# A change to a kernel

A Trainium2 kernel in raw Bass. Each change is traced through the code before it is run; then its result is given, and at the end why.

## The inputs

From the reference program:

~~~python
kernel_name = 'mk_conv_preact_d2_conv_nchw384_r4_25cd39'
_drawn_inputs = setup_inputs
def setup_inputs(seed: int=0):
    np.random.seed(seed)
    _w = jnp.asarray
    def _rec_inputs():
        import jax
        import jax.numpy as jnp
        _gk = jax.random.key(seed)
        x = -0.0002221 + 1 * jax.random.normal(jax.random.fold_in(_gk, 1), (16, 96, 16, 16), jnp.float32)
        return x
    x = _rec_inputs()
    def _L0_conv_setup():
        import jax, jax.numpy as jnp
        import numpy as np
        from jax import lax
        NUM_HEADS = 8
        EPS = 1e-12
        def _l2norm(t):
            n = jnp.sqrt(jnp.sum(t * t, axis=-1, keepdims=True))
            return t / jnp.maximum(n, EPS)
        key = jax.random.key(seed)
        k1, k2, k3, k4 = jax.random.split(key, 4)
        b, c, h, w = (16, 96, 16, 16)
        x = jax.random.normal(k1, (b, c, h, w), dtype=jnp.float32)
        w_qkv = jax.random.normal(k2, (3 * c, c), dtype=jnp.float32) * (1.0 / np.sqrt(c))
        w_dw = jax.random.normal(k3, (3 * c, 1, 3, 3), dtype=jnp.float32) * (1.0 / 3.0)
        w_proj = jax.random.normal(k4, (c, c), dtype=jnp.float32) * (1.0 / np.sqrt(c))
        temperature = jnp.ones((1, NUM_HEADS, 1, 1), dtype=jnp.float32)
        return {'x': x, 'w_qkv': w_qkv, 'w_dw': w_dw, 'w_proj': w_proj, 'temperature': temperature}
    _L0_conv_all = _L0_conv_setup()
    _L0_conv_in = {k: v for k, v in _L0_conv_all.items() if k in ('w_qkv', 'w_dw', 'w_proj', 'temperature')}
    del _L0_conv_all
    def _L1_conv_setup():
        import jax, jax.numpy as jnp
        import numpy as np
        B, C, H, W = (32, 96, 28, 28)
        E, HID, K = (4, 96, 2)
        key = jax.random.key(seed)
        ks = jax.random.split(key, 5)
        x = jax.random.normal(ks[0], (B, C, H, W), jnp.float32)
        gate_w = jax.random.normal(ks[1], (C, E), jnp.float32) * 0.02
        gate_b = jnp.zeros((E,), jnp.float32)
        w1 = jax.random.normal(ks[2], (E, HID, C), jnp.float32) * 0.02
        b1 = jnp.zeros((E, HID), jnp.float32)
        w2 = jax.random.normal(ks[3], (E, C, HID), jnp.float32) * 0.02
        b2 = jnp.zeros((E, C), jnp.float32)
        return {'x': x, 'gate_w': gate_w, 'gate_b': gate_b, 'w1': w1, 'b1': b1, 'w2': w2, 'b2': b2}
    _L1_conv_all = _L1_conv_setup()
    _L1_conv_in = {k: v for k, v in _L1_conv_all.items() if k in ('gate_w', 'gate_b', 'w1', 'b1', 'w2', 'b2')}
    del _L1_conv_all
    return {'x': x, 'L0_conv_w_qkv': _L0_conv_in['w_qkv'], 'L0_conv_w_dw': _L0_conv_in['w_dw'], 'L0_conv_w_proj': _L0_conv_in['w_proj'], 'L0_conv_temperature': _L0_conv_in['temperature'], 'L1_conv_gate_w': _L1_conv_in['gate_w'], 'L1_conv_gate_b': _L1_conv_in['gate_b'], 'L1_conv_w1': _L1_conv_in['w1'], 'L1_conv_b1': _L1_conv_in['b1'], 'L1_conv_w2': _L1_conv_in['w2'], 'L1_conv_b2': _L1_conv_in['b2']}
def setup_inputs(seed=0):
    import zlib
    import numpy as np
    out = dict(_drawn_inputs(seed))
    spreads = {'L0_conv_temperature': (1.0, 0.6),
     'L1_conv_gate_b': (0.0, 0.8),
     'L1_conv_b1': (0.0, 0.335),
     'L1_conv_b2': (0.0, 0.1)}
    factors = {'L1_conv_gate_w': 8.0}
    for name, (base, spread) in spreads.items():
        noise = np.random.default_rng([zlib.crc32(name.encode()), seed]).standard_normal(out[name].shape)
        drawn = base * np.exp(spread * noise) if base else spread * noise
        out[name] = jnp.asarray(drawn.astype(out[name].dtype))
    for name, factor in factors.items():
        out[name] = (out[name] * factor).astype(out[name].dtype)
    return out
~~~

## The kernel

This version passes the check below. Parts that the changes do not touch are left out, as marked.

~~~python
from contextlib import ExitStack
import concourse.bass as bass
from concourse import mybir
ALU = mybir.AluOpType
ACT = mybir.ActivationFunctionType
AX = mybir.AxisListType
F32 = mybir.dt.float32
F16 = mybir.dt.float16
BF16 = mybir.dt.bfloat16
B, C, H, W = 16, 96, 16, 16
HW = H * W
PAIRS = B // 2
# ... lines 13 to 23 left out
L2_EPS = 1e-12
X_SCALE = 16.0
W_SCALE = 16.0
TINY = 1e-20
U = 3
CT = 16
VP = W + 1
VLEN = H * VP
PACKS = 6
NT = PAIRS * TILES
CHUNKS = [(0, 4), (4, PAIRS)]
HT = PAIRS * MT
CHAIN_COLS = [(0, 2), (2, 6), (6, 10), (10, 12), (12, 20), (20, 24), (24, 26), (26, 30), (30, 32)]
TURN_CHAIN = {0: 1, 1: 2, 3: 3, 4: 4, 6: 5, 7: 6}
# ... lines 38 to 45 stand in the diff
_at = 0
for _n, _w in CONSTS:
    CONST_AT[_n] = (_at, _at + _w)
    _at += _w
CONST_W = _at
def build(nc, x, w_qkv, w_dw, w_proj, temperature, gate_w, gate_b, w1, b1, w2, b2, consts, out):
    ctx = ExitStack()
    with ctx:
        def sb(name, shape, dt=F32):
            return ctx.enter_context(nc.sbuf_tensor(name, shape, dt))
        def sem(name):
            return ctx.enter_context(nc.semaphore(name))
        cst = sb("cst", [128, CONST_W])
        def const(name, parts):
# ... lines 60 to 111 left out
        x_a = [sb(f"x_a{p}", [128, *grid], F16) for p in range(2)]
        x_b = [sb(f"x_b{p}", [128, *grid], F16) for p in range(2)]
        x_c = [sb(f"x_c{p}", [C, *grid[1:]], F16) for p in range(2)]
        x_lo = [sb(f"x_lo{p}", [C, *grid], F16) for p in range(2)]
# ... lines 116 to 236 left out
        hi_ready = sem("hi_ready")
        lo_mid = sem("lo_mid")
        lo_ready = sem("lo_ready")
        packed = [sem(f"packed{p}") for p in range(2)]
# ... lines 241 to 272 left out
        logit_free = sem("logit_free")
# ... lines 274 to 293 left out
        b2_ready = sem("b2_ready")
        x1_biased = sem("x1_biased")
        second_done = sem("second_done")
        mixed_done = sem("mixed_done")
        y_done = sem("y_done")
        y_taken = sem("y_taken")
        stored = [sem(f"stored{p}") for p in range(2)]
        x_dram = x.rearrange("(i b) c h w -> i c b (h w)", b=2)
        out_dram = out.rearrange("(i b) c h w -> i c b (h w)", b=2)
        def wait(eng, s, value):
            if value > 0:
                eng.wait_ge(s, value)
        def chunk(c):
            return slice(CHUNKS[c][0] * TILES, CHUNKS[c][1] * TILES)
# ... lines 308 to 314 stand in the diff
            return sum(taps_of(k) for k in range(i))
        def ones_before(i):
            return sum(1 for k in ONE_TAP if k < i)
        def tap_columns(t):
            at = QK * (t % 2)
            return slice(at, at + QK)
        def bank_taps(g):
            return slice(2 * g, min(2 * g + 2, TAPS))
        def bank_view(g):
            n = 1 if g == 4 else 2
            return wc_ps[g][0:C, 0:n * QK].rearrange("p (t o) -> p t o", t=n)
        def inner(t, dx):
            return t[0:C, dx, :, 1:H + 1, :]
        def window(t, half, dy):
            r = 8 * half + dy
            return t[:, r:r + 8, :].rearrange("c h w -> c (h w)")
        def v_window(dy, dx):
            at = (1 + dy) * VP + 1 + dx
            return v_ps[0:C, :].rearrange("c (b s) -> c b s", b=2)[:, :, at:at + VLEN]
        def by_dve(h):
            return sum(1 for n in RELU_DVE if n <= h)
        def wait_hidden_taken(eng, h):
            if h in RELU_DVE:
                eng.wait_ge(hid_by_dve, by_dve(h))
            else:
                eng.wait_ge(hid_by_act, h + 1 - by_dve(h))
        block = ctx.enter_context(nc.Block())
        @block.sync
        def _(eng):
            def load(i):
                eng.dma_start(x_sb[:, i, :].rearrange("c (b t) -> c b t", b=2), x_dram[i]).then_inc(in_x[i], 16)
            def pack(i):
# ... lines 347 to 359 stand in the diff
            load(1)
            load(2)
            for dst, src in ((wproj_sb[:, :], w_proj), (gate_w_sb[:, :], gate_w),
                             (w1_sb[:, :, :], w1.rearrange("e d c -> (e d) c")
                              .rearrange("(m p) c -> p m c", p=128)),
                             (w2_sb[:, :].rearrange("p (e d) -> p e d", e=EXPERTS), w2.rearrange("e o d -> o e d")),
                             (b2_sb[:, :], b2),
                             (gate_b_sb[:, :], gate_b.unsqueeze(0).broadcast_to([128, EXPERTS])),
                             (temp_all[:, :], temperature.rearrange("a h b c -> a (h b c)").broadcast_to([C, HEADS]))):
# ... lines 369 to 383 stand in the diff
                eng.wait_ge(y_taken, i + 1)
                eng.dma_start(out_dram[i], out_sb[i % 2][:, :].rearrange("c (b t) -> c b t", b=2))\
                   .then_inc(stored[i % 2], 16)
            for b in range(2):
                eng.wait_ge(y_taken, PAIRS + b)
                eng.dma_start(out_dram[PAIRS - 1][:, b, :], out_sb[1][:, b * HW:(b + 1) * HW]).then_inc(stored[1], 16)
            eng.wait_ge(stored[0], 16 * PAIRS // 2)
            eng.wait_ge(stored[1], 16 * (PAIRS // 2 + 1))
        @block.scalar
        def _(eng):
            eng.dma_start(cst[:, :], consts).then_inc(in_c, 16)
            def copy_proj():
                eng.wait_ge(proj_T, 1)
                eng.copy(wprojT[:, :], out_ps[0:C, 0:C]).then_inc(proj_set, 1)
# ... lines 398 to 405 left out
            def last_taps(first, last):
                eng.wait_ge(dw_set, 1)
                for t in range(first, last):
# ... lines 409 to 441 left out
            def square_dev(k):
                lo, hi = CHAIN_COLS[k]
                eng.wait_ge(mean_ready, k + 1)
                eng.activation(dev2[:, lo:hi], norm_ps[k][0:C, DEVI + lo:DEVI + hi], ACT.Square).then_inc(dev_ready, 1)
            def normalise(i):
# ... lines 447 to 458 left out
                eng.copy(inner(x_a[p], 1), src).then_inc(hi_mid, 1)
            def normalise_first():
                eng.wait_ge(norm_done, 1)
                eng.wait_ge(pads_set, 1)
                for b in range(2):
# ... lines 464 to 467 left out
                    eng.copy(inner(x_a[0], 1)[:, b], src).then_inc(hi_mid, 1)
            def shift_high_second():
                src = xs[0][:, HW:T].rearrange("c (h w) -> c h w", w=W)
                eng.copy(inner(x_a[0], 0)[:, 1, :, 1:W], src[:, :, 0:W - 1])
                eng.copy(inner(x_a[0], 2)[:, 1, :, 0:W - 1], src[:, :, 1:W]).then_inc(hi_ready, 1)
            def shift_high(i):
                p = i % 2
                src = xs[p][:, :].rearrange("c (b h w) -> c b h w", b=2, w=W)
                eng.copy(inner(x_a[p], 0)[:, :, :, 1:W], src[:, :, :, 0:W - 1])
                eng.copy(inner(x_a[p], 2)[:, :, :, 0:W - 1], src[:, :, :, 1:W]).then_inc(hi_ready, 1)
            def shift_low(i):
                p = i % 2
                eng.wait_ge(lo_mid, i + 2)
                src = inner(x_lo[p], 1)
                eng.copy(inner(x_lo[p], 0)[:, :, :, 1:W], src[:, :, :, 0:W - 1])
                eng.copy(inner(x_lo[p], 2)[:, :, :, 0:W - 1], src[:, :, :, 1:W]).then_inc(lo_ready, 1)
            def heads_exp(a):
                eng.wait_ge(max_ready, a + 1)
                for b in range(2):
                    e = eng.activation(sc_exp[:, b, :], sc_qk[:, b, :], ACT.Exp, bias=neg_max[:, b:b + 1],
                                       accum_out=sc_sum[:, b:b + 1])
                e.then_inc(exp_ready, 1)
            def take_mix(a):
                eng.wait_ge(mix_done, a + 1)
                wait(eng, out_done, a)
                eng.copy(mix_sb[:, :, :], mix_ps[0:C, 0:QK].rearrange("p (b o) -> p b o", b=2)).then_inc(mix_ready, 1)
            def normalise2(i):
                at = 16 + 2 * i
                eng.wait_ge(norm_done, Y_CHAIN[i] + 1)
                wait(eng, gate_done, i - 3)
                wait(eng, xn2_lo_ready, i - 3)
                for b in range(2):
                    a = eng.activation(xn2[i % 4][:, b * HW:(b + 1) * HW], x_sb[:, i, b * HW:(b + 1) * HW],
                                       ACT.Identity, scale=rstd[:, at + b:at + b + 1], bias=shift[:, at + b:at + b + 1])
                    if i == PAIRS - 1 and b == 0:
                        a.then_inc(xn2_half, 1)
                a.then_inc(xn2_ready, 1)
# ... lines 505 to 507 left out
            def relu(h):
                m, n = h // MT, h % MT
                eng.wait_ge(hid_done, h + 1)
                eng.activation(hidden[:, m, n, :], hid_ps[h % 4], ACT.Relu, bias=b1_scaled[:, n:n + 1])\
                   .then_inc(hid_by_act, 1)
# ... lines 513 to 516 left out
            def gate_exps(c):
                eng.wait_ge(g_in_ready, c + 1)
                eng.activation(g_exp[:, chunk(c), :], g_in[:, chunk(c), :], ACT.Exp).then_inc(g_exp_ready, 1)
            def top_exps(c):
                eng.wait_ge(top_diff_ready, c + 1)
                eng.activation(top_exp[:, chunk(c)], top_diff[:, chunk(c)], ACT.Exp).then_inc(top_exp_ready, 1)
# ... lines 523 to 534 left out
            square_dev(0)
# ... lines 536 to 542 left out
            for i in range(PAIRS):
# ... lines 544 to 546 left out
                if i in ONE_TAP:
# ... lines 548 to 550 left out
                if i == 0:
                    square_dev(TURN_CHAIN[i])
                if i + 1 < PAIRS:
                    normalise(i + 1)
                if i >= 2:
                    take_mix(i - 2)
                if i > 0 and i in TURN_CHAIN:
                    square_dev(TURN_CHAIN[i])
# ... lines 559 to 562 left out
                if i >= 5:
                    normalise2(i - 5)
                    high_xn2(i - 5)
                if i == PAIRS - 1:
                    normalise2(3)
                    high_xn2(3)
                if 1 <= i < PAIRS - 1:
                    heads_exp(i - 1)
                if i == 1:
                    copy_proj()
                if i == 5:
                    copy_w1()
                if i == 6:
                    copy_w2()
            take_qk(7, 1)
            heads_exp(6)
            relu(0)
            normalise2(4)
# ... lines 581 to 610 stand in the diff
            eng.wait_ge(bias_done, 1)
# ... lines 612 to 623 stand in the diff
        @block.gpsimd
        def _(eng):
            eng.memset(minus_half[:, :], -0.5).then_inc(ones_set, 1)
            for p in range(2):
                for t in (x_a[p], x_lo[p]):
                    for row in (0, H + 1):
                        eng.memset(t[0:C, :, :, row, :], 0.0)
                    eng.memset(inner(t, 0)[:, :, :, 0:1], 0.0)
                    z = eng.memset(inner(t, 2)[:, :, :, W - 1:W], 0.0)
                z.then_inc(pads_set, 1)
            eng.memset(ones[:, :], 1.0).then_inc(ones_set, 1)
            eng.memset(ones_bf[:, :], 1.0).then_inc(ones_bf_set, 1)
            eng.memset(beaten[:, :, :], 0.0).then_inc(beaten_zero, 1)
            def low_first():
                for b in range(2):
                    eng.wait_ge(hi_mid, b + 1)
                    eng.tensor_tensor(inner(x_lo[0], 1)[:, b], xs[0][:, b * HW:(b + 1) * HW].rearrange("c (h w) -> c h w", w=W),
                                      inner(x_a[0], 1)[:, b], ALU.subtract).then_inc(lo_mid, 1)
            def low_parts(i):
# ... lines 643 to 645 left out
                eng.tensor_tensor(inner(x_lo[p], 1), xs[p][:, :].rearrange("c (b h w) -> c b h w", b=2, w=W),
                                  inner(x_a[p], 1), ALU.subtract).then_inc(lo_mid, 1)
# ... lines 648 to 674 left out
            for i in range(1, PAIRS):
# ... lines 676 to 678 left out
                if i - 1 in ONE_TAP:
# ... lines 680 to 697 left out
        def _(eng):
# ... lines 699 to 703 left out
            def turn_taps(first, last):
                for t in range(first, last):
# ... lines 706 to 714 left out
            def prepare_w1():
                eng.wait_ge(w1_step, 5)
                eng.wait_ge(mix_ready, 4)
                for m in range(MT):
                    mm = eng.transpose(mix_ps[0:C, m * 128:(m + 1) * 128], w1_scaled[:, m, :], const("ident", 128))
                mm.then_inc(w1_T, 1)
            def prepare_w2():
                eng.wait_ge(mix_ready, 5)
                for m in range(MT):
                    mm = eng.transpose(mix_ps[:, C * m:C * (m + 1)], w2_sb[:, m * 128:(m + 1) * 128],
                                       const("ident", C)[:, 0:C])
                mm.then_inc(w2_T, 1)
            def conv_taps(i, n, first, last):
                p, b, half = i % 2, n // 2, n % 2
# ... lines 729 to 735 stand in the diff
                    for t in range(first, last):
                        dy, dx = t // 3, t % 3
                        if i == 0 and n == 0 and t % 2 == 0:
                            eng.wait_ge(wc_hi_set, t // 2 + 1)
                            eng.wait_ge(wc_lo_set, t // 2 + 1)
                        hi, lo = (window(x[p][0:C, dx, b], half, dy) for x in (x_a, x_lo))
                        eng.matmul(to, hi, w_a[0:C, t, :], start=(t == 0), stop=False, skip_group_check=True)
                        eng.matmul(to, hi, w_b[0:C, t, :], start=False, stop=False, skip_group_check=True)
# ... lines 744 to 752 stand in the diff
                        eng.matmul(to, window(x_a[p][:, dx, b], half, dy), w_a[:, t, :], start=(t == 0), stop=False,
                                   skip_group_check=True)
                        mm = eng.matmul(to, window(x_b[p][:, dx, b], half, dy), w_b[:, t, :], start=False,
                                        stop=False, skip_group_check=True)
                        if dx == 2:
                            mm = eng.matmul(to, window(x_c[p][:, b], half, dy), w_c[:, dy, :], start=False,
                                            stop=(t == TAPS - 1), skip_group_check=True)
                if last == TAPS:
                    mm.then_inc(tile_done, 1)
            def keep_warm(n, to=qk_ps[0]):
                for _ in range(n):
                    eng.matmul(to[:, 0:128], ones[:, :], ones[:, :], start=True, stop=True)
            def norm_means(k, gates):
                lo, hi = CHAIN_COLS[k]
                eng.wait_ge(mv_ready, k + 1)
                if k < 8:
                    wait(eng, norm_done, k)
                    wait(eng, logit_free, gates)
# ... lines 771 to 777 left out
            def norm_vars(k):
                lo, hi = CHAIN_COLS[k]
                eng.wait_ge(vd_ready, k + 1)
                eng.matmul(norm_ps[k][0:C, VAR + lo:VAR + hi], const("avg", C), var_dev[:, lo:hi], start=True, stop=True)\
                   .then_inc(var_ready, 1)
            def project_v(i, images=(0, 1)):
# ... lines 784 to 791 left out
                for b in images:
                    to = v_bank[b][0:C, VP:VP + VLEN].rearrange("c (h w) -> c h w", w=VP)[:, :, 1:VP]
                    for n, (wt, xt) in enumerate(((wv_hi, x_a), (wv_lo, x_a), (wv_hi, x_lo))):
# ... lines 795 to 809 left out
                    for b in range(2):
                        at = SQ + 2 * kind + b
                        mm = eng.matmul(sc_ps[0:C, at:at + copies], sq_sum[:, b, kind * C:(kind + 1) * C],
                                        ones[:, 0:copies], start=True, stop=True)
                mm.then_inc(gram_done, 1)
            def spread_rk(a):
                eng.wait_ge(diag_ready, a + 1)
                eng.matmul(sc_ps[0:C, RK:RK + 2 * D], const("head", C), k_diag[:, :, :].rearrange("p b e -> p (b e)"),
                           start=True, stop=True).then_inc(rk_done, 1)
            def mix_heads(a):
                eng.wait_ge(attn_ready, a + 1)
                if a == 0:
                    eng.wait_ge(proj_set, 1)
                if a == 4:
# ... lines 824 to 831 stand in the diff
            def apply_mix(a):
                eng.wait_ge(mix_ready, a + 1)
                if a in ONE_TAP:
                    eng.wait_ge(v_done, ones_before(a) + 1)
                else:
                    eng.wait_ge(tap_done, taps_before(a + 1))
                wait(eng, x1_done, a)
                for b in range(2):
                    mm = eng.matmul(out_ps[0:C, b * HW:(b + 1) * HW], mix_sb[:, b, :],
                                    v_acc[a % 3][:, b, :].rearrange("c (h w) -> c h w", w=VP)[:, :, 0:W],
                                    start=True, stop=True)
                mm.then_inc(out_done, 1)
            def gate(p, chains, mixes, copies=1):
                if p < PAIRS - 1:
                    eng.wait_ge(xn2_ready, p + 1)
                else:
                    eng.wait_ge(xn2_half, 1)
                wait(eng, logit_free, min(p, 5))
                if p < 3:
                    eng.wait_ge(norm_done, chains)
                else:
                    eng.wait_ge(mix_ready, mixes)
                for t in range(TILES):
                    if p == PAIRS - 1 and t == TILES // 2:
                        eng.wait_ge(xn2_ready, p + 1)
                    at = QK + 16 * (p - 3) + 4 * t
                    to = small_ps[:, 96 + 16 * p + 4 * t:96 + 16 * p + 4 * t + EXPERTS * copies] if p < 3 else \
                        mix_ps[:, at:at + EXPERTS * copies]
                    mm = eng.matmul(to, xn2[p % 4][:, t * 128:(t + 1) * 128],
                                    gate_w_sb[:, :].unsqueeze(1).broadcast_to([C, copies, EXPERTS]), start=True, stop=True)
                mm.then_inc(gate_done, 1)
            def first(h):
                m, n = h // MT, h % MT
                if h >= 4:
                    wait_hidden_taken(eng, h - 4)
                elif h < 2:
                    eng.wait_ge(qk_taken, 2 * PAIRS - 1 + h)
                else:
                    eng.wait_ge(tap_done, taps_before(PAIRS))
                    wait(eng, v_one_set, ones_before(PAIRS))
                if n == 0:
                    eng.wait_ge(xn2_lo_ready, m + 1)
                to = hid_ps[h % 4]
                eng.matmul(to, w1_hi[:, n, :], xn2_hi[:, m, :], start=True, stop=False)
                eng.matmul(to, w1_lo[:, n, :], xn2_hi[:, m, :], start=False, stop=False)
                eng.matmul(to, w1_hi[:, n, :], xn2_lo[:, m, :], start=False, stop=True).then_inc(hid_done, 1)
            norm_means(0, 0)
            norm_vars(0)
# ... lines 880 to 893 left out
            for i in range(PAIRS):
# ... lines 895 to 897 left out
                if i >= 2:
                    mix_heads(i - 2)
# ... lines 900 to 903 left out
                if i == 0:
                    conv_taps(i, 1, 0, 3)
                    norm_vars(TURN_CHAIN[i])
# ... lines 907 to 910 left out
                if i >= 2:
                    apply_mix(i - 2)
                if i > 0 and i in TURN_CHAIN:
                    norm_vars(TURN_CHAIN[i])
# ... lines 915 to 920 left out
                    prepare_w2()
                conv_taps(i, 3, 0, 3)
                if i >= 1:
                    spread_rk(i - 1)
                conv_taps(i, 3, 3, TAPS)
                if i in (5, 6):
                    gate(i - 5, {5: 5, 6: 6}[i], 0)
                if i == 0:
                    keep_warm(4, mix_ps)
                if i + 1 < PAIRS:
                    project_v(i + 1)
            first(0)
            gram(7)
            norms(7, 48)
# ... lines 935 to 964 stand in the diff
                if n == 0:
# ... lines 966 to 973 stand in the diff
                       present_bf[:, :, :].rearrange("p r e -> p (r e)"), start=True, stop=True)
            for r in range(2):
                mm = eng.matmul(small_ps[0:EXPERTS, 16 + r:17 + r], present_bf[:, r, :], ones_bf[:, 0:1],
                                start=True, stop=True)
            mm.then_inc(count_done, 1)
            def weight(i):
                if i == 0:
                    eng.wait_ge(x1_done, PAIRS)
                elif i == 1:
                    wait_hidden_taken(eng, HT - 4)
                else:
                    eng.wait_ge(coef_set, MT * (i - 1))
                    eng.wait_ge(b2_ready, i - 1)
                c = i // 4
                eng.wait_ge(u_taken, c + 1)
                for k in range(TILES):
                    t = TILES * i + k - CT * c
                    mm = eng.matmul(w0_ps[i % 2][:, 128 * k:128 * (k + 1)],
# ... lines 992 to 1000 stand in the diff
            first(23)
            weight(1)
            def second(i):
                if i == 0:
                    eng.wait_ge(mix_ready, PAIRS)
                    eng.wait_ge(logit_free, PAIRS)
                elif i == 1:
                    wait_hidden_taken(eng, HT - 2)
                else:
# ... lines 1010 to 1017 stand in the diff
            def last_second(i):
                for b in range(2):
                    wait_hidden_taken(eng, HT - 1 - 2 * b)
                for m in range(MT):
                    eng.wait_ge(mixed_done, MT * i + m + 1)
                    for b in range(2):
                        t = slice(b * HW, (b + 1) * HW)
                        mm = eng.matmul(y_last[b][0:C, t], w2T[:, m, :], h_mixed[i % 2][:, m, t], start=(m == 0),
                                        stop=(m == MT - 1))
                        if m == MT - 1:
                            mm.then_inc(y_done, 1)
# ... lines 1029 to 1034 stand in the diff
                if i + 2 < PAIRS:
                    weight(i + 2)
            last_second(PAIRS - 1)
        @block.vector
        def _(eng):
            def prep_scales():
                eng.wait_ge(in_w, 32)
                eng.tensor_reduce(max_w[:, :], wqkv_sb[:, :, :], AX.X, ALU.max, apply_absolute_value=True)
                eng.tensor_reduce(max_dw[:, :], wdw_sb[:, :, :], AX.X, ALU.max, apply_absolute_value=True)\
                   .then_inc(prep, 1)
            def combine_scales():
                eng.wait_ge(prep, 1)
                eng.tensor_tensor(row_max[:, 0:2], max_w[:, 0:2], max_dw[:, 0:2], ALU.mult)
                eng.tensor_copy(row_max[:, 2:3], max_w[:, 2:3]).then_inc(prep, 1)
                eng.wait_ge(prep, 2)
# ... lines 1050 to 1062 left out
            def combine(first, last):
                n = last - first
                eng.wait_ge(dw_set, 1)
                eng.tensor_tensor(wc[:, first:last, :].rearrange("p t (s c) -> p t s c", s=2),
                                  wqkv_sb[:, 0:2, :].unsqueeze(1).broadcast_to([C, n, 2, C]),
                                  dw_scaled[:, first:last, :].unsqueeze(3).broadcast_to([C, n, 2, C]), ALU.mult)\
# ... lines 1069 to 1135 left out
            def add_dev(k):
                lo, hi = CHAIN_COLS[k]
                eng.wait_ge(mv_ready, k + 1)
                eng.wait_ge(dev_ready, k + 1)
                eng.tensor_tensor(var_dev[:, lo:hi], mv[:, lo:hi, 1], dev2[:, lo:hi], ALU.add).then_inc(vd_ready, 1)
# ... lines 1141 to 1150 left out
            OUTER = [(dy, dx) for dy in (-1, 0, 1) for dx in (-1, 0, 1) if (dy, dx) != (0, 0)]
            def taps(i, lo, hi):
                if lo == 0:
                    eng.wait_ge(v_init, i + 1)
                    if i in ONE_TAP:
                        eng.wait_ge(v_one_set, ones_before(i) + 1)
                for n in range(lo, min(hi, taps_of(i))):
                    dy, dx = OUTER[n]
                    t = 3 * (dy + 1) + dx + 1
                    wait(eng, tap_done, taps_before(i) + n)
                    eng.scalar_tensor_tensor(out=v_acc[i % 3][:, :, :], in0=v_window(dy, dx), scalar=v_taps[:, t:t + 1],
# ... lines 1162 to 1212 left out
            def take_logits(p, n=1):
                eng.wait_ge(gate_done, p + n)
                eng.scalar_tensor_tensor(
                    out=logits[:, p:p + n, :, :].rearrange("p i t e -> p (i t) e"),
                    in0=logit_ps(p, n).rearrange("p (t e) -> p t e", e=EXPERTS), scalar=1.0 / X_SCALE,
                    in1=gate_b_sb[:, :].unsqueeze(1).broadcast_to([128, n * TILES, EXPERTS]),
                    op0=ALU.mult, op1=ALU.add).then_inc(logit_free, n)
            def relu(h):
                m, n = h // MT, h % MT
                eng.wait_ge(hid_done, h + 1)
                eng.tensor_scalar(hidden[:, m, n, :], hid_ps[h % 4], b1_scaled[:, n:n + 1], 0.0, ALU.add, ALU.max)\
                   .then_inc(hid_by_dve, 1)
# ... lines 1225 to 1229 left out
            def gate_logits(c):
                t = chunk(c)
                flat = logits[:, :, :, :].rearrange("p i t e -> p (i t) e")[:, t, :]
                eng.wait_ge(logit_free, CHUNKS[c][1])
                step(eng.tensor_reduce(g_max[:, t], flat, AX.X, ALU.max))
                eng.tensor_tensor(g_in[:, t, :], flat, g_max[:, t].unsqueeze(2).broadcast_to(list(flat.shape)),
                                  ALU.subtract).then_inc(g_in_ready, 1)
            def gate_compare(c):
                t = chunk(c)
                n = t.stop - t.start
                pairs = beaten[:, t, :].rearrange("p t (e j) -> p t e j", e=EXPERTS)
                eng.wait_ge(g_exp_ready, c + 1)
                if c == 0:
                    eng.wait_ge(beaten_zero, 1)
                for e in range(EXPERTS):
                    own = g_exp[:, t, e:e + 1]
                    if e > 0:
                        b = eng.tensor_tensor(pairs[:, :, e, 0:e], g_exp[:, t, 0:e], own.broadcast_to([128, n, e]),
                                              ALU.is_ge)
                    if e + 1 < EXPERTS:
                        b = eng.tensor_tensor(pairs[:, :, e, e + 1:EXPERTS], g_exp[:, t, e + 1:EXPERTS],
                                              own.broadcast_to([128, n, EXPERTS - 1 - e]), ALU.is_gt)
                b.then_inc(compared, 1)
            def gate_rank(c):
                t = chunk(c)
                eng.wait_ge(compared, c + 1)
                step(eng.tensor_reduce(rank[:, t, :], beaten[:, t, :].rearrange("p t (e j) -> p t e j", e=EXPERTS),
                                       AX.X, ALU.add))
            def gate_present(c):
                t = chunk(c)
                eng.tensor_scalar(chosen[:, 0, t, :], rank[:, t, :], 0.0, None, ALU.is_equal)
                step(eng.tensor_scalar(chosen[:, 1, t, :], rank[:, t, :], 1.0, None, ALU.is_equal))
                step(eng.tensor_reduce(present[:, c, :, :], chosen[:, :, t, :].rearrange("p r t e -> p r e t"),
                                       AX.X, ALU.max))
                if c == 1:
                    eng.tensor_tensor(present_bf[:, :, :], present[:, 0, :, :], present[:, 1, :, :], ALU.max)\
                       .then_inc(present_ready, 1)
            def gate_scores(c):
                t = chunk(c)
                n = t.stop - t.start
                step(eng.tensor_reduce(g_sum[:, t], g_exp[:, t, :], AX.X, ALU.add))
                step(eng.reciprocal(g_rec[:, t], g_sum[:, t]))
                step(eng.tensor_tensor(g_prob[:, t, :], g_exp[:, t, :],
                                       g_rec[:, t].unsqueeze(2).broadcast_to([128, n, EXPERTS]), ALU.mult))
                step(eng.tensor_tensor(top_all[:, :, t, :], chosen[:, :, t, :],
                                       g_prob[:, t, :].unsqueeze(1).broadcast_to([128, 2, n, EXPERTS]), ALU.mult))
                step(eng.tensor_reduce(top[:, :, t], top_all[:, :, t, :], AX.X, ALU.add))
                eng.tensor_tensor(top_diff[:, t], top[:, 1, t], top[:, 0, t], ALU.subtract).then_inc(top_diff_ready, 1)
            def gate_weights(c):
                t = chunk(c)
                eng.wait_ge(top_exp_ready, c + 1)
                step(eng.tensor_scalar(top_den[:, t], top_exp[:, t], 1.0, None, ALU.add))
                step(eng.reciprocal(top_w[:, t], top_den[:, t]))
            def gate_split(c):
                t = chunk(c)
                part = [u_tok[:, c, p * CT:(p + 1) * CT] for p in range(U)]
                step(eng.tensor_copy(part[0], top_w[:, t]))
                step(eng.tensor_tensor(tw_rest[:, t], top_w[:, t], part[0], ALU.subtract))
                step(eng.tensor_copy(part[1], tw_rest[:, t]))
                eng.tensor_tensor(part[2], tw_rest[:, t], part[1], ALU.subtract).then_inc(u_ready, 1)
# ... lines 1290 to 1294 left out
            add_dev(0)
# ... lines 1296 to 1303 left out
            shift_image(x_a[0], 0, hi_mid, hi_first)
            shift_image(x_lo[0], 0, lo_mid, lo_first)
# ... lines 1306 to 1308 left out
            shift_image(x_lo[0], 1, lo_mid, lo_ready)
# ... lines 1310 to 1312 left out
            add_dev(1)
# ... lines 1314 to 1322 left out
            for i in range(1, PAIRS):
                taps(i, 0, 4)
                if i in TURN_CHAIN:
                    add_dev(TURN_CHAIN[i])
# ... lines 1327 to 1347 left out
                    x_stats(7)
                if i == 4:
                    prep_w1()
                if i == 5:
                    low_w1()
                if i + 1 in TURN_CHAIN:
                    channel_means(TURN_CHAIN[i + 1])
                if i in (5, 6):
                    take_logits(i - 5)
            sum_squares_last()
            head_attn(6)
            head_norms(7)
            head_scores(7)
            take_logits(2)
# ... lines 1362 to 1395 stand in the diff
            eng.scalar_tensor_tensor(out=slope_e[:, 0, :], in0=small_ps[:, COUNT:COUNT + EXPERTS], scalar=1.0,
                                     in1=slope_e[:, 1, :], op0=ALU.min, op1=ALU.subtract).then_inc(cols_step, 1)
            eng.scalar_tensor_tensor(out=slope_cols[:, 0:1], in0=small_ps[0:EXPERTS, 16:17], scalar=1.0,
                                     in1=slope_cols[:, 1:2], op0=ALU.min, op1=ALU.subtract).then_inc(cols_step, 1)
            eng.wait_ge(cols_step, 1)
            step(eng.tensor_tensor(slope_own[:, :, :, :], slope_e[:, :, :].unsqueeze(2).broadcast_to([128, 2, MT, EXPERTS]),
# ... lines 1402 to 1409 stand in the diff
                    wait_hidden_taken(eng, MT * i + m)
                    eng.wait_ge(coef_set, MT * i + m + 1)
                    eng.tensor_tensor(h_mixed[i % 2][:, m, :], h_mixed[i % 2][:, m, :], hidden[:, i, m, :], ALU.mult)\
                       .then_inc(mixed_done, 1)
            def add(i):
                eng.wait_ge(second_done, MT * (i + 1))
                eng.wait_ge(x1_biased, i + 1)
                wait(eng, stored[i % 2], 16 * (i // 2))
# ... lines 1418 to 1428 stand in the diff
                add(i - 1)
            for b in range(2):
                t = slice(b * HW, (b + 1) * HW)
                eng.wait_ge(y_done, b + 1)
                eng.wait_ge(x1_biased, PAIRS)
                eng.wait_ge(stored[1], 16 * (PAIRS // 2 - 1))
                eng.tensor_tensor(out_sb[1][:, t], x_sb[:, PAIRS - 1, t], y_last[b][0:C, t], ALU.add).then_inc(y_taken, 1)
def constants():
    import numpy as np
    c = np.arange(C)
    t = {n: np.zeros((128, w), np.float32) for n, w in CONSTS}
    t["ident"][:] = np.eye(128)
    same = (c[:, None] // GROUP == c[None, :] // GROUP) / GROUP
    t["avg"][:C] = same
# ... lines 1443 to 1467 left out
~~~

## The check

Each version is built for the chip and then run in the instruction-level simulator with its race detector on. The run must end, and the outputs must be finite and agree with the reference within bounds. A version can fail by a data race, a semaphore race, a deadlock, NaN or inf, wrong values, a read of memory that it has not written, or a refusal by the build. The simulator fills memory that was never written with NaN and refuses most reads of bytes that still belong to an earlier tile.

## Change 1, to the kernel above

~~~diff
--- before.py
+++ after.py
@@ -38,8 +38,8 @@
 X_CHAIN = [0, 1, 1, 2, 2, 3, 4, 4]
 Y_CHAIN = [4, 4, 5, 5, 6, 7, 7, 8]
 STATS_BEFORE = [1, 3, 5, 7, 10, 12, 13, 15, 16]
-RELU_DVE = (8, 9, 18, 20, 22)
-ONE_TAP = ()
+RELU_DVE = (6, 7, 18, 20, 22)
+ONE_TAP = (2, 3, 4, 5)
 CONSTS = [("ident", 128), ("avg", C), ("dev", C), ("head", C), ("slot", D), ("tri", 16),
           ("own", 12), ("tiles", CT)]
 CONST_AT = {}
@@ -308,7 +308,7 @@
         def uT_ps(n):
             return sc_ps[0:U * CT, 128 * n:128 * n + 64].bitcast(BF16)
         def pair_packed(i):
-            return 16 * PACKS * (i // 2 + 1)
+            return 16 * PACKS * (i // 2 if i % 2 == 0 else (i + 1) // 2)
         def taps_of(i):
             return 7 if i in ONE_TAP else 8
         def taps_before(i):
@@ -347,13 +347,12 @@
                 p = i % 2
                 eng.wait_ge(hi_ready, i + 1)
                 wait(eng, tile_done, 4 * (i - 1))
-                b = slice(1 if i == 0 else 0, 2)
-                eng.dma_start(x_b[p][0:C, :, b], x_a[p][0:C, :, b]).then_inc(packed[p], 16)
+                eng.dma_start(x_b[p][0:C], x_a[p][0:C]).then_inc(packed[p], 16)
                 eng.wait_ge(lo_ready, i + 1)
-                eng.dma_start(x_a[p][C:128, :, b], x_lo[p][0:32, :, b]).then_inc(packed[p], 16)
-                eng.dma_start(x_b[p][C:128, :, b], x_lo[p][32:64, :, b]).then_inc(packed[p], 16)
+                eng.dma_start(x_a[p][C:128], x_lo[p][0:32]).then_inc(packed[p], 16)
+                eng.dma_start(x_b[p][C:128], x_lo[p][32:64]).then_inc(packed[p], 16)
                 for dx in range(3):
-                    eng.dma_start(x_c[p][32 * dx:32 * dx + 32, b], x_lo[p][64:C, dx, b]).then_inc(packed[p], 16)
+                    eng.dma_start(x_c[p][32 * dx:32 * dx + 32], x_lo[p][64:C, dx]).then_inc(packed[p], 16)
             load(0)
             eng.dma_start(wqkv_sb[:, :, :], w_qkv.rearrange("(s o) c -> o s c", s=3)).then_inc(in_w, 16)
             eng.dma_start(wdw_sb[:, :, :], w_dw.rearrange("(s o) a b c -> o s (a b c)", s=3)).then_inc(in_w, 16)
@@ -369,15 +368,14 @@
                 eng.dma_start(dst, src).then_inc(in_late, 16)
             eng.dma_start(b1_sb[:, :], b1.rearrange("e d -> (e d)").rearrange("(m p) -> p m", p=128),
                           allow_slow_non_contiguous=True).then_inc(in_late, 16)
+            for i in range(3, PAIRS):
+                load(i)
             eng.wait_ge(wc_hi_set, 5)
             eng.dma_start(w_a[C:128, :, :], w_a[0:32, :, :]).then_inc(w_packed, 16)
             eng.dma_start(w_b[C:128, :, :], w_a[32:64, :, :]).then_inc(w_packed, 16)
             for dx in range(3):
                 eng.dma_start(w_c[32 * dx:32 * dx + 32, :, :],
                               w_a[64:C, :, :].rearrange("c (y x) o -> c y x o", y=3)[:, :, dx, :]).then_inc(w_packed, 16)
-            pack(0)
-            for i in range(3, PAIRS):
-                load(i)
             for i in range(1, PAIRS):
                 pack(i)
             for i in range(PAIRS - 1):
@@ -581,30 +579,32 @@
             take_mix(6)
             relu(1)
             high_xn2(4)
+            heads_exp(7)
             relu(2)
-            heads_exp(7)
+            take_mix(7)
             relu(3)
-            take_mix(7)
-            gate_exps(0)
             square_dev(7)
             relu(4)
+            square_dev(8)
+            gate_exps(0)
             relu(5)
-            relu(6)
-            square_dev(8)
             normalise2(5)
+            normalise2(6)
+            normalise2(7)
+            relu(8)
+            gate_exps(1)
             high_xn2(5)
-            normalise2(6)
-            relu(7)
-            normalise2(7)
-            top_exps(0)
+            relu(9)
             high_xn2(6)
             relu(10)
             high_xn2(7)
-            gate_exps(1)
-            for h in range(11, 16):
+            for h in (11, 12, 13, 14):
+                relu(h)
+            top_exps(0)
+            for h in (15, 16, 17):
                 relu(h)
             take_u(0)
-            for h in (16, 17, 19, 21):
+            for h in (19, 21):
                 relu(h)
             coefs(0)
             relu(23)
@@ -612,12 +612,11 @@
             eng.copy(bias_col[:, :], small_ps[0:C, BIAS:BIAS + 2]).then_inc(bias_ready, 1)
             eng.wait_ge(bias_ready, 1)
             bias_tile(0)
+            top_exps(1)
             coefs(1)
             bias_tile(1)
             for i in range(2, PAIRS):
                 if i == 3:
-                    top_exps(1)
-                if i == 4:
                     take_u(1)
                 coefs(i)
                 bias_tile(i)
@@ -729,7 +728,10 @@
                 if half == 0 and first == 0:
                     wait(eng, qk_taken, 2 * i + b - 1)
                 to = qk_ps[b][:, half * QK:(half + 1) * QK]
-                if i == 0 and n < 2 or i == 1 and n == 0:
+                if i == 0 or i == 1 and n == 0:
+                    if i == 0 and n == 2 and first == 0:
+                        eng.wait_ge(hi_ready, 1)
+                        eng.wait_ge(lo_ready, 1)
                     if n == 0 and first == 0:
                         eng.wait_ge(hi_first if i == 0 else hi_ready, i + 1 if i > 0 else 1)
                         eng.wait_ge(lo_first if i == 0 else lo_ready, i + 1 if i > 0 else 1)
@@ -744,9 +746,9 @@
                         mm = eng.matmul(to, lo, w_a[0:C, t, :], start=False, stop=(t == TAPS - 1),
                                         skip_group_check=True)
                 else:
-                    if first == 0 and i == 0 and n == 2:
+                    if first == 0 and i == 1 and n == 1:
                         eng.wait_ge(w_packed, 16 * 5)
-                    if first == 0 and n == {0: 2, 1: 1}.get(i, 0):
+                    if first == 0 and n == (1 if i == 1 else 0):
                         eng.wait_ge(packed[p], pair_packed(i))
                     for t in range(first, last):
                         dy, dx = t // 3, t % 3
@@ -824,8 +826,6 @@
                     eng.wait_ge(w1_lo_set, 1)
                 if a == 5:
                     eng.wait_ge(w2_set, 1)
-                if a == PAIRS - 1:
-                    eng.wait_ge(logit_free, 4)
                 for b in range(2):
                     mm = eng.matmul(mix_ps[0:C, b * C:(b + 1) * C], attn[:, b, :], wprojT[:, :], start=True, stop=True)
                 mm.then_inc(mix_done, 1)
@@ -935,30 +935,30 @@
             gate(2, 7, 0, 24)
             mix_heads(6)
             first(1)
+            spread_rk(7)
+            apply_mix(6)
             first(2)
-            apply_mix(6)
-            spread_rk(7)
-            gate(3, 0, 7, 24)
+            mix_heads(7)
             first(3)
-            mix_heads(7)
-            first(4)
             apply_mix(7)
             norm_means(7, 3)
+            gate(3, 0, 8, 24)
             norm_vars(7)
-            first(5)
-            first(6)
+            first(4)
             gate(4, 0, 8, 24)
             norm_means(8, 3)
+            first(5)
+            norm_vars(8)
+            first(6)
             first(7)
-            norm_vars(8)
+            gate(5, 0, 8, 24)
             first(8)
+            gate(6, 0, 8, 24)
             first(9)
-            gate(5, 0, 8, 24)
-            first(10)
-            gate(6, 0, 8, 24)
-            first(11)
             gate(7, 0, 8, 24)
-            for h in range(12, 20):
+            for h in range(10, 12):
+                first(h)
+            for h in range(12, 18):
                 first(h)
             def turn_u(n):
                 eng.wait_ge(u_ready, n + 1)
@@ -966,8 +966,6 @@
                     eng.wait_ge(norm_done, 9)
                     eng.wait_ge(bf_set, 1)
                 eng.transpose(uT_ps(n), u_tok[:, n, :], ident_bf[:, :]).then_inc(uT_done, 1)
-            turn_u(0)
-            first(20)
             eng.wait_ge(present_ready, 1)
             eng.wait_ge(ones_bf_set, 1)
             eng.matmul(small_ps[:, COUNT:COUNT + 2 * EXPERTS], ones_bf[:, :],
@@ -992,9 +990,11 @@
                                     tile_rows[:, t:t + 1].broadcast_to([U * CT, 128]), u_sb[:, c, :],
                                     start=True, stop=True)
                 mm.then_inc(w0_done, 1)
+            for h in range(18, 22):
+                first(h)
+            turn_u(0)
+            first(22)
             weight(0)
-            first(21)
-            first(22)
             eng.wait_ge(cols_step, 2)
             eng.matmul(small_ps[0:C, BIAS:BIAS + 2], b2_sb[:, :], slope_cols[:, :], start=True, stop=True)\
                .then_inc(bias_done, 1)
@@ -1010,8 +1010,6 @@
                     eng.wait_ge(y_taken, i - 1)
                 to = y_ps[i % 2][0:C, :]
                 for m in range(MT):
-                    if i == 2 and m == 2:
-                        turn_u(1)
                     eng.wait_ge(mixed_done, MT * i + m + 1)
                     mm = eng.matmul(to, w2T[:, m, :], h_mixed[i % 2][:, m, :], start=(m == 0), stop=(m == MT - 1))\
                         .then_inc(second_done, 1)
@@ -1029,6 +1027,7 @@
             second(0)
             weight(2)
             second(1)
+            turn_u(1)
             weight(3)
             for i in range(2, PAIRS - 1):
                 second(i)
@@ -1362,34 +1361,32 @@
             head_factors(7)
             head_max(7)
             add_mix(6)
-            take_logits(3)
             head_attn(7)
-            gate_logits(0)
             x1_stats(6)
             channel_means(7)
-            gate_compare(0)
             add_mix(7)
+            add_dev(7)
             x1_stats(7)
             channel_means(8)
-            add_dev(7)
-            gate_rank(0)
             add_eps(7)
-            gate_present(0)
+            take_logits(3)
+            gate_logits(0)
             make_shift(7)
             add_dev(8)
             take_logits(4)
             add_eps(8)
+            gate_compare(0)
             make_shift(8)
-            gate_scores(0)
-            relu(8)
-            relu(9)
+            relu(6)
+            relu(7)
+            gate_rank(0)
+            gate_present(0)
             take_logits(5, 3)
             gate_logits(1)
-            gate_weights(0)
             gate_compare(1)
             gate_rank(1)
             gate_present(1)
-            gate_split(0)
+            gate_scores(0)
             eng.wait_ge(count_done, 1)
             eng.tensor_scalar(slope_e[:, 1, :], small_ps[:, COUNT + EXPERTS:COUNT + 2 * EXPERTS], 1.0, None, ALU.min)
             step(eng.tensor_scalar(slope_cols[:, 1:2], small_ps[0:EXPERTS, 17:18], 1.0, None, ALU.min))
@@ -1402,8 +1399,11 @@
                                    const("own", 128).rearrange("p (m e) -> p m e", m=MT).unsqueeze(1)
                                    .broadcast_to([128, 2, MT, EXPERTS]), ALU.mult))
             eng.tensor_reduce(slope[:, :, :], slope_own[:, :, :, :], AX.X, ALU.add).then_inc(slope_ready, 1)
+            gate_weights(0)
+            gate_split(0)
             relu(18)
             relu(20)
+            gate_scores(1)
             relu(22)
             def mix(i):
                 for m in range(MT):
@@ -1418,11 +1418,10 @@
                 eng.tensor_tensor(out_sb[i % 2][:, :], x_sb[:, i, :], y_ps[i % 2][0:C, :], ALU.add).then_inc(y_taken, 1)
             mix(0)
             mix(1)
-            gate_scores(1)
+            gate_weights(1)
+            gate_split(1)
             add(0)
             mix(2)
-            gate_weights(1)
-            gate_split(1)
             add(1)
             for i in range(3, PAIRS):
                 mix(i)
~~~

### Trace

1. Hunks in order.
 - `RELU_DVE` becomes (6, 7, 18, 20, 22); `ONE_TAP` becomes (2, 3, 4, 5).
 - `pair_packed` counts one pack fewer on the even parity.
 - `pack` always copies both images into `x_a/x_b/x_c`.
 - SP: loads 3..7 move ahead of the weight packing; `pack(0)` goes.
 - ACT tail is reordered; `top_exps(1)` and `take_u(1)` come earlier.
 - `conv_taps`: pair 0 takes the unpacked path for all four tiles; the `w_packed` wait moves to pair 1, tile 1.
 - `mix_heads(7)` loses `wait_ge(logit_free, 4)`.
 - PE tail: gates, `spread_rk(7)`, `turn_u(0)`, `turn_u(1)` and `weight(0)` move.
 - DVE tail is reordered.

2. Does every packed wait still have its increments? `packed[0]` now gets 96 from each of packs 2, 4, 6; `packed[1]` gets 96 from packs 1, 3, 5, 7. The new `pair_packed` gives 96 at i=1, 96 at i=2, 192 at i=3, 192 at i=4, 288 at i=6, 384 at i=7. These are exactly the totals. Pair 0 has no packed wait left, since `if i == 0 or i == 1 and n == 0` sends it elsewhere. The unseen body of `normalise` may call `pair_packed(i - 2)`; at i=2 that is 0, which `wait` skips.

3. Who writes what pair 0, tiles 2 and 3 now read? They read partitions 0:C of `x_a[0]` and `x_lo[0]`, image 1. Tile 2 waits `hi_ready` 1 and `lo_ready` 1. The first comes from `shift_high_second`, on ACT's FIFO after the centre copy; the second from `shift_image(x_lo[0], 1, lo_mid, lo_ready)` on DVE, itself behind `lo_mid`. `pads_set` precedes the ACT copies through `normalise_first`. The weight waits `wc_hi_set`/`wc_lo_set` up to 5 were taken at n == 0, t = 8, earlier on PE. Bytes and order are covered.

4. Is `x_lo[0]` now overwritten while tile 3 reads it? Pair 2's low part needs `inner(x_a[0], 1)` of pair 2, and that centre may only be rewritten after pair 0's tiles, which read `x_a[0]` in both versions. The waits are in left-out lines 447-458 and 643-645, but the passing code already needed tile 3 finished before that write. `pack(2)` waits `tile_done` 4. Pair 1, tile 0 reads partitions 0:C while `pack(1)` writes C:128 of `x_a[1]`: disjoint.

5. SP order: loads 3..7 have no waits, then `wc_hi_set` 5, then `pack(1)` on `hi_ready` 2. No image load now depends on pair 0's shifts. `w_packed` reaches 80 and is awaited at i == 1, n == 1, the first packed read. This holds.

6. ONE_TAP counts. `taps_of` is 7 for four pairs, so `taps_before(8)` = 4*8 + 4*7 = 60, awaited by `first(2)` together with `v_one_set` 4. `taps` stops at `min(hi, 7)`, dropping only tap (1, 1). The ACT and Pool code that supplies it lies at 548-550 and 680 on, left out; `apply_mix` waits `v_done` 1 to 4 for pairs 2 to 5. Printed counters agree.

7. Relu split. ACT runs 0-5, 8-17, 19, 21, 23; DVE runs 6, 7, 18, 20, 22. All 24 appear once and ascending on each engine. `first(10)` needs `hid_by_dve` 1; `first(12)` needs `hid_by_act` 9-2 = 7, met after relu(8). `weight(1)` needs h=20, DVE count 4. Correct.

8. Does `mix_heads(7)` without the logit wait collide in the `mix_ps` bank? The Trainium skill's PSUM page says engines must be kept apart by bank and quadrant, not by address. Old `gate(3)` preceded `mix_heads(7)`. Now `gate(3, 0, 8, 24)` follows it and waits `mix_ready` 8, so `take_mix(7)` has read. `mix_heads(7)` itself waits `attn_ready` 8, behind `heads_exp(7)`, which stands after `take_mix(6)` on ACT. `gate(4)` waits `logit_free` 4, `gate(5)` waits 5; gates 6 and 7 are read only after `gate_done` 8. The bank is kept.

9. Middle of the tail, for cycles. DVE's `add_dev(7)` needs `square_dev(7)`, behind relu(3) and `norm_means(7)`; PE reaches that after `apply_mix(7)`, needing `x1_done` 7 and `mv_ready` 8, both earlier on DVE. `norm_vars(7)` follows `gate(3)`, whose `logit_free` 3 and `mix_ready` 8 are met. `take_logits(3)` releases `gate(4)`; `norm_means(8)` then releases `square_dev(8)`. `gate_exps(0)` needs `gate_logits(0)`, before `add_dev(8)` on DVE. `gate_compare(0)` needs `gate_exps(0)`, which stands before relu(5). No loop.

10. `normalise2(7)` waits `norm_done` 9, from `make_shift(8)`: `norm_vars(8)` is behind `first(5)`, needing only relu(1). It also needs `gate_done` 4 and `xn2_lo_ready` 4, met. ACT now does `normalise2(7)` before `high_xn2(5)`. Could Pool insist on low part 5 before its share of chain 8? Pool's tail is left out, so this stays open; no printed line shows such a wait.

11. `gate_exps(1)` before relu(9): it needs `gate(7)`, behind `first(9)`, which needs relu(5) and `xn2_lo_ready` 4. PE gets there. `top_exps(0)` after relu(14) needs `gate_scores(0)`, behind `gate_present(1)`, which needs `gate_exps(1)` only. PE waits `present_ready` after `first(17)`, whose slot needs relu(13), before `top_exps(0)`. Clear.

12. `take_u(0)` on ACT precedes relu(19). `turn_u(0)` follows `first(21)`, which needs relu(17), already ahead of `take_u(0)`. `u_ready` 1 is from `gate_split(0)`, ahead of DVE's relu(18). `first(23)` needs relu(19); `weight(0)` comes before it, so `coefs(0)` can run before relu(23).

13. End. `top_exps(1)` needs `gate_scores(1)`, before relu(22). `mix(1)` needs `coefs(1)`, right after it. `gate_split(1)` follows `mix(1)`; `turn_u(1)` follows `second(1)`, which needs `mixed_done` 6. `take_u(1)` at i == 3 then precedes `coefs(3)`, and `weight(4)` has `u_taken` 2. `uT_ps(1)` lies in `sc_ps`; `take_u(0)` finished reading it long before, through `weight(0)`. The last trip, `mix(7)` and `last_second`, keeps its waits.

14. `spread_rk(7)` earlier: its order against DVE's reads of `sc_ps` rests on `diag_ready` 8; the `apply_mix(6)` formerly in front waited only `mix_ready` 7, `x1_done` 6 and the taps, none of which follows pair 7's head work. Nothing is lost.

15. Weighing. No printed line yields a fault. The riskiest new access is the unpacked read of `x_lo[0]` image 1, closed by `eng.wait_ge(lo_ready, 1)`; the main doubt is the unseen Pool order around chain 8 and the one-tap bodies, where a failure would most likely be a deadlock. The forecast is a pass.

Verdict before the run: it passes the check (chance of passing: 80 in 100).

### Result

The version passed the check. It also gave the right result on a Trainium2 chip.

## Why change 1 passed

A near version deadlocked:

~~~text
DeadlockException: Deadlock detected!
simulate(): machine quiescent with 30 timeline(s) still parked — deadlock:
  core 0 I-139: parked on SemWait { wait: SyncWait { sync_type: semaphore, id: 214, ant_name: Some("y_taken"), wait_mode: sem_ge_imm, wait_value: Some(1), wait_reg: None }, receive_overhead_ns: 0 }
  core 0 I-1992: parked on SemWait { wait: SyncWait { sync_type: semaphore, id: 204, ant_name: Some("u_ready"), wait_mode: sem_ge_imm, wait_value: Some(1), wait_reg: None }, receive_overhead_ns: 12 }
[cut]
~~~

From that version to this one:

~~~diff
--- before.py
+++ after.py
@@ -602,7 +602,8 @@
                 relu(h)
             top_exps(0)
-            relu(15)
+            for h in (15, 16, 17):
+                relu(h)
             take_u(0)
-            for h in (16, 17, 19, 21):
+            for h in (19, 21):
                 relu(h)
             coefs(0)
@@ -958,5 +959,5 @@
             for h in range(10, 12):
                 first(h)
-            for h in range(12, 20):
+            for h in range(12, 18):
                 first(h)
             def turn_u(n):
@@ -966,6 +967,4 @@
                     eng.wait_ge(bf_set, 1)
                 eng.transpose(uT_ps(n), u_tok[:, n, :], ident_bf[:, :]).then_inc(uT_done, 1)
-            turn_u(0)
-            first(20)
             eng.wait_ge(present_ready, 1)
             eng.wait_ge(ones_bf_set, 1)
@@ -992,7 +991,9 @@
                                     start=True, stop=True)
                 mm.then_inc(w0_done, 1)
+            for h in range(18, 22):
+                first(h)
+            turn_u(0)
+            first(22)
             weight(0)
-            first(21)
-            first(22)
             eng.wait_ge(cols_step, 2)
             eng.matmul(small_ps[0:C, BIAS:BIAS + 2], b2_sb[:, :], slope_cols[:, :], start=True, stop=True)\
~~~

The tightest place is the ordering between `turn_u(0)` and the count matmuls. On DVE, `eng.wait_ge(count_done, 1)` now stands ahead of `gate_weights(0)` and `gate_split(0)`, and `gate_split(0)` makes the first `u_ready`. In this version PE waits `present_ready`, issues the count matmuls with `mm.then_inc(count_done, 1)`, and only later reaches `turn_u(0)`.

The near version called `turn_u(0)` before those matmuls. PE then waited for `u_ready` 1, while DVE stood at `count_done`, which PE could not yet raise. The message shows I-1992 parked on `u_ready` value 1. It does not name the partner, but `count_done` follows from the code. I-139, waiting for `y_taken` 1, is likely SP's first store, a downstream victim.

In the kernel before the change, `gate_split(0)` came before the `count_done` wait, so the early `turn_u(0)` was safe there.

The move needs a second edit. `first(21)` now precedes `turn_u(0)` and needs `relu(17)`, so ACT must run relu 15 to 17 before `take_u(0)`; leaving 16 and 17 behind it would close another cycle (not run).

The rule is the code's own: a wait's producer must not sit, on another in-order queue, behind a second wait whose own producer comes after the first wait.

The trace in hindsight. Steps 11 and 12 did the deciding work. Step 11 has PE reach `present_ready` without a cycle. Step 12 puts `first(21)` after relu(17), ahead of `take_u(0)`, and takes `u_ready` from `gate_split(0)`. Neither names the `count_done` wait in front of `gate_split(0)`, the very edge that hung the near version, and step 15 ranked the `lo_ready` read as riskiest.



Steps 2, 4, 6 and 10 leaned on left-out lines. The pass settles, for the simulator, the doubts over Pool near chain 8 and the one-tap bodies; the correct chip run agrees.

To carry over. When blocks are reordered on several engine queues, recheck each moved wait's producer for waits standing in front of it. Here `gate_split(0)` moved behind `count_done`, so `turn_u(0)` had to move behind the count matmuls; and since `first(20)` and `first(21)` were put ahead of it, relu 16 and 17 had to move ahead of `take_u(0)`.
